# A change to a kernel

A Trainium2 kernel in raw Bass. Each change is traced through the code before it is run; then its result is given, and at the end why.

## The inputs

From the reference program:

~~~python
kernel_name = 'mk_decoder_postln_d1_seqx_r4_9d6765'
~~~

The reference program's inputs, by name, type and shape:

~~~text
x: float32 [16, 256, 256]
ctx_1024: float32 [16, 256, 256]
L0_attn_norm_w: float32 [256]
L0_attn_skip_w: float32 [512, 256]
L0_attn_in_w: float32 [512, 256]
L0_attn_conv_w: float32 [512, 1, 4]
L0_attn_conv_b: float32 [512]
L0_attn_Wd1: float32 [64, 512]
L0_attn_Wd2_w: float32 [512, 64]
L0_attn_Wd2_b: float32 [512]
L0_attn_WB: float32 [16, 512]
L0_attn_WC: float32 [16, 512]
L0_attn_A_log: float32 [512, 16]
L0_attn_W_D: float32 [512]
L0_attn_out_w: float32 [256, 512]
L0_xattn_Wq_w: float32 [256, 256]
L0_xattn_Wq_b: float32 [256]
L0_xattn_Wk_w: float32 [256, 256]
L0_xattn_Wk_b: float32 [256]
L0_xattn_Wv_w: float32 [256, 256]
L0_xattn_Wv_b: float32 [256]
L0_xattn_Wo_w: float32 [256, 256]
L0_xattn_Wo_b: float32 [256]
L0_ffn_gate_w: float32 [15, 256]
L0_ffn_fc1_w: float32 [15, 512, 256]
L0_ffn_fc1_b: float32 [15, 512]
L0_ffn_geglu_mult: float32 [15, 256]
L0_ffn_fc2_w: float32 [15, 256, 256]
L0_ffn_fc2_b: float32 [15, 256]
L0_ffn_s_fc1_w: float32 [1024, 256]
L0_ffn_s_fc1_b: float32 [1024]
L0_ffn_s_geglu_mult: float32 [512]
L0_ffn_s_fc2_w: float32 [256, 512]
L0_ffn_s_fc2_b: float32 [256]
~~~

## The kernel

This version passes the check below. Parts that the changes do not touch are left out, as marked.

~~~python
import numpy as np
import concourse.bass as bass
from concourse import mybir
from contextlib import ExitStack
F32 = mybir.dt.float32
BF16 = mybir.dt.bfloat16
ALU = mybir.AluOpType
ACT = mybir.ActivationFunctionType
AXX = mybir.AxisListType.X
P = 128
B, L, D = 16, 256, 256
T = B * L
TT = L // P
NT = T // P
DC = D // P
EI = 512
EC = EI // P
NS = 16
DD = 64
TAPS = 4
NBC = 2 * NS
MB = 4
EB = P // MB
NQ = NS // MB
JB = P // EB
ITERS = EC * NQ
POOL_HC = ((0, 2), (2,), (0, 2), (0,))
ZK = DD + NBC + 1
FAR = 1e20
A_LEAST = -1e-16
RING = 6
LEAD = RING // 2 - 1
HCS = 3
# ... lines 34 to 36 left out
FEC, FSC = FE // P, FS // P
# ... lines 38 to 45 left out
XW = D + 16
# ... lines 47 to 54 left out
class Chain:
    def __init__(self, eng, sem, base, per):
        self.eng, self.sem, self.base, self.per, self.n = eng, sem, base, per, 0
    def link(self, ins):
        self.n += 1
        ins.then_inc(self.sem, 1)
        self.eng.wait_ge(self.sem, self.base + self.n)
    def close(self):
        assert self.n == self.per, (self.n, self.per)
def mamba_phase(nc, dram, X, ident):
    with ExitStack() as ctx:
# ... lines 66 to 69 left out
        def sem(name):
            return ctx.enter_context(nc.semaphore(name))
        w_in = sb("w_in", [P, DC, EI])
        w_skip = sb("w_skip", [P, DC, EI])
        w_db = sb("w_db", [P, EC, DD + NBC])
        w_d2 = sb("w_d2", [ZK, EI])
        w_out = sb("w_out", [P, EC, D])
        norm_w = sb("norm_w", [P, DC])
        conv_w = sb("conv_w", [P, EC, TAPS])
        conv_b = sb("conv_b", [P, EC])
        w_D = sb("w_D", [P, EC])
        a_log = sb("a_log", [P, EC, NQ, JB])
        a_neg = sb("a_neg", [P, EC, NQ, JB])
        conv_diag = sb("conv_diag", [P, EC, TAPS, P])
        d_diag = sb("d_diag", [P, EC, P])
        sel = sb("sel", [P, EB])
        half_ident = sb("half_ident", [P, P])
        x_stats = sb("x_stats", [P, NT, 6])
        x_mv = sb("x_mv", [P, NT, 2])
        ms = sb("ms", [P, NT])
        rstd = sb("rstd", [P, NT])
        nt1 = sb("nt1", [P, NT])
        nt2 = sb("nt2", [P, NT])
# ... lines 93 to 95 left out
        skip_raw = sb("skip_raw", [P, EC, L])
        zcor = skip_raw
        u = [sb(f"u{j}", [P, EC, L]) for j in range(2)]
        skip = [sb(f"skip{j}", [P, EC, L]) for j in range(2)]
        db = sb("db", [ZK, L])
# ... lines 101 to 105 left out
        delta_n = [sb(f"delta_n{j}", [P, JB, 2, L]) for j in range(2)]
        dx_n = [sb(f"dx_n{j}", [P, JB, 2, L]) for j in range(2)]
        bc_n = [sb(f"bc_n{j}", [P, 2, NQ, L]) for j in range(2)]
        inject = sb("inject", [P, RING, JB, L])
        h_pool = sb("h_pool", [P, 2, JB, L])
        hc = sb("hc", [P, HCS, JB, L])
# ... lines 112 to 114 left out
        mv = sb("mv", [P, TT, 2])
        var, ln_var, r0, r1, r2, shift = (sb(n, [P, TT]) for n in ("var", "ln_var", "r0", "r1", "r2", "shift"))
        r3 = sb("r3", [P, TT])
        ps_h = [ps(f"ps_h{j}", [P, JB, L]) for j in range(2)]
        ps_y = [ps(f"ps_y{j}", [P, 2, L]) for j in range(2)]
# ... lines 120 to 129 stand in the diff
        f_db, f_db_sb, f_z, f_zabs, f_zexp, f_zln, f_zcor, f_sp, f_delta, f_dx = (
            sem("f_" + n) for n in ("db", "db_sb", "z", "zabs", "zexp", "zln", "zcor", "sp", "delta", "dx"))
        bc_saved, delta_saved, dx_saved = sem("bc_saved"), sem("delta_saved"), sem("dx_saved")
        bc_read = [sem(f"bc_read{j}") for j in range(2)]
        delta_dup = [sem(f"delta_dup{j}") for j in range(2)]
        dx_dup = [sem(f"dx_dup{j}") for j in range(2)]
        s_decay, s_inject, s_h, s_hc, s_hc_pool, s_sum, s_sum_pool = (
            sem("s_" + n) for n in ("decay", "inject", "h", "hc", "hc_pool", "sum", "sum_pool"))
        gated, out_done, row_step, root_step, x_made = (
            sem("t_" + n) for n in ("gated", "out", "row_step", "root_step", "x"))
# ... lines 140 to 142 left out
        def by_pool(k):
            c, nq = divmod(k % ITERS, NQ)
            return nq in POOL_HC[c]
        pool_upto = [0]
        for k in range(B * ITERS):
            pool_upto.append(pool_upto[-1] + by_pool(k))
        def hc_count(k):
# ... lines 150 to 170 stand in the diff
                sp.dma_start(X[:, part, 0:D], x_t[:, part, :]).then_inc(x_in, 16)
            sp.dma_start(w_out[:, :, :], dram["out_wT"].rearrange("(c p) d -> p c d", p=P)).then_inc(w_last, 16)
            def spread_bc(b):
                sp.wait_ge(f_db_sb, b + 1)
# ... lines 175 to 181 stand in the diff
                    sp.dma_start(bc_n[b % 2][m * EB:(m + 1) * EB, :, :, :].rearrange("p s q t -> p (s q t)"),
                                 bc_dram[b, m:m + 1, :].to_broadcast([EB, 2 * NQ * L])).then_inc(bc_read[b % 2], 16)
            def save_delta(b, hf):
                n = b * 2 + hf + 1
                sp.wait_ge(f_delta, n)
                sp.dma_start(dup_dram[b, 0, hf], delta[:, :, :].rearrange("p c t -> p (c t)")).then_inc(delta_saved, 16)
            def save_dx(b, hf):
                n = b * 2 + hf + 1
                sp.wait_ge(f_dx, n)
                sp.dma_start(dup_dram[b, 1, hf], dx[:, :, :].rearrange("p c t -> p (c t)")).then_inc(dx_saved, 16)
            def spread_delta(b, hf):
                if b >= 1:
                    sp.wait_ge(s_decay, (b - 1) * ITERS + (hf + 1) * ITERS // 2)
                sp.wait_ge(delta_saved, 16 * (b * 2 + hf + 1))
# ... lines 196 to 204 stand in the diff
                                 dup_dram[b, 1, hf].rearrange("(j e) r -> e j r", j=JB)).then_inc(dx_dup[hf], 16)
            for b in range(B):
# ... lines 207 to 214 stand in the diff
                spread_dx(b, 1)
        @block.gpsimd
        def _(g):
            nc.gpsimd.memset(xin[:, :, 0:TAPS - 1], 0.0).then_inc(pads_set, 1)
            nc.gpsimd.memset(delta[:, :, 0:1], FAR).then_inc(pads_set, 1)
            g.wait_ge(pads_set, 2)
            nc.gpsimd.memset(db[ZK - 1:ZK, :], 1.0).then_inc(pads_set, 1)
            def make_injects(p):
                if p >= B * ITERS // 2:
                    return
                b, i = divmod(2 * p, ITERS)
# ... lines 226 to 236 stand in the diff
                    bc_n[b % 2][:, 0, nq:nq + 2, None, :].to_broadcast([P, 2, JB, L]), ALU.mult).then_inc(s_inject, 1)
            def weigh(k):
                b, i = divmod(k, ITERS)
                n = pool_count(k)
                g.wait_ge(s_h, k + 1)
                nc.gpsimd.tensor_tensor(
                    h_pool[:, n % 2, :, :], h_pool[:, n % 2, :, :],
                    bc_n[b % 2][:, 1, i % NQ:i % NQ + 1, :].to_broadcast([P, JB, L]), ALU.mult).then_inc(s_hc_pool, 1)
            for p in range(LEAD):
                make_injects(p)
            for p in range(B * ITERS // 2):
# ... lines 248 to 252 left out
        def _(act):
            loads = ((norm_w[:, :], dram["norm_w"]),
                     (w_in[:, :, :], dram["in_wT"].rearrange("(c p) e -> p c e", p=P)),
                     (w_skip[:, :, :], dram["skip_wT"].rearrange("(c p) e -> p c e", p=P)),
                     (conv_b[:, :], dram["conv_b"]))
            for n, (dst, src) in enumerate(loads):
                act.dma_start(dst, src).then_inc(w_first if n < 2 else w_loaded, 16)
            act.preload_act_table_set(EXP_LN)
# ... lines 261 to 267 stand in the diff
                    act.wait_ge(f_tr, b)
                for s in range(TT):
                    t = b * TT + s
                    last = nc.scalar.activation(xn[:, s, :], X[:, t, 0:D], ACT.Copy, scale=rstd[:, t:t + 1])
                last.then_inc(f_xn, 1)
            def scale_xT(b):
                act.wait_ge(f_tr, b + 1)
                for c in range(DC):
                    last = nc.scalar.activation(xnT[:, c, :], ps_a[:, c, :], ACT.Copy, scale=norm_w[:, c:c + 1])
                last.then_inc(f_xnT, 1)
            def take_xin(b, hf):
                act.wait_ge(f_in, b * 2 + hf + 1)
                nc.scalar.activation(xin[:, hf * 2:hf * 2 + 2, TAPS - 1:], (ps_a if hf else ps_b)[:, :, :],
# ... lines 281 to 292 stand in the diff
                    if n % 2 == 0:
# ... lines 294 to 299 stand in the diff
                act.wait_ge(f_db, b + 1)
                if b >= 1:
                    act.wait_ge(bc_saved, 16 * b)
                nc.scalar.activation(db[0:DD + NBC, :], ps_a[0:DD + NBC, 0, :], ACT.Copy).then_inc(f_db_sb, 1)
            def softplus_exp(b, hf):
                at, src = slice(hf * 2, hf * 2 + 2), ps_b if hf else ps_a
# ... lines 306 to 309 left out
                nc.scalar.activation(zabs[:, at, :], src[:, :, :], ACT.Abs, scale=2.0).then_inc(f_zabs, 1)
                act.wait_ge(f_zabs, n)
                nc.scalar.activation(zexp[:, at, :], zabs[:, at, :], ACT.Exp, scale=-1.0).then_inc(f_zexp, 1)
            def softplus_log(b, hf):
                at, n = slice(hf * 2, hf * 2 + 2), b * 2 + hf + 1
# ... lines 315 to 320 left out
            def take_delta(b, hf):
                n = b * 2 + hf
                act.wait_ge(f_sp, n + 1)
                if n >= 1:
                    act.wait_ge(delta_saved, 16 * n)
                nc.scalar.activation(delta[:, :, 1:], (ps_b if hf else ps_a)[:, :, 1:], ACT.Copy).then_inc(f_delta, 1)
            def layernorm_root(b):
# ... lines 328 to 330 left out
                nc.scalar.activation(r0[:, :], ln_var[:, :], ACT.Exp, scale=-0.5).then_inc(root_step, 1)
            def normalize(b):
                act.wait_ge(row_step, row(b, SHIFT))
                for s in range(TT):
                    last = nc.scalar.activation(X[:, b * TT + s, 0:D], res[:, s, :], ACT.Identity,
                                                scale=r2[:, s:s + 1], bias=shift[:, s:s + 1])
                last.then_inc(x_made, 1)
            def make_decay(k):
                if k >= B * ITERS:
# ... lines 340 to 346 stand in the diff
                        act.wait_ge(s_h, k - 1)
                    else:
                        act.wait_ge(s_hc, hc_count(k - 2))
                for j in range(JB):
                    last = nc.scalar.activation(ps_h[k % 2][:, j, :], delta_n[c // 2][:, j, c % 2, :], ACT.Exp,
                                                scale=a_neg[:, c, nq, j:j + 1])
                last.then_inc(s_decay, 1)
# ... lines 354 to 368 stand in the diff
                softplus_exp(0, hf)
# ... lines 370 to 385 stand in the diff
                make_decay(k + 2)
                if front and i == 2:
                    silus(b + 1)
                if front and i == 4:
# ... lines 390 to 404 left out
                if entry and i in (14, 15):
                    take_skip(b + 2, i - 14)
                if tail and i == 13:
                    normalize(b - 1)
            layernorm_root(B - 1)
            normalize(B - 1)
            act.wait_ge(x_made, B)
        @block.vector
# ... lines 413 to 419 stand in the diff
                for t in range(part.start, part.stop):
                    last = nc.vector.bn_aggr(x_mv[:, t, :], x_stats[:, t, :])
                chain.link(last)
                chain.link(nc.vector.tensor_tensor(nt1[:, part], x_mv[:, part, 0], x_mv[:, part, 0], ALU.mult))
                chain.close()
# ... lines 425 to 431 stand in the diff
                chain.link(nc.vector.tensor_scalar(nt1[:, part], nt1[:, part], -0.5, 1.5, ALU.mult, ALU.add))
                chain.close()
                nc.vector.tensor_tensor(rstd[:, part], nt1[:, part], nt2[:, part], ALU.mult).then_inc(rstd_made, 1)
# ... lines 435 to 452 stand in the diff
                if n >= 1:
                    v.wait_ge(dx_saved, 16 * n)
                v.wait_ge(f_u, b * (EC + 1) + EC)
                nc.vector.tensor_tensor(dx[:, :, :], (ps_b if hf else ps_a)[:, :, :], u[b % 2][:, at, :],
# ... lines 457 to 463 stand in the diff
                        v.wait_ge(s_sum_pool, n - 2)
                    out = h_pool[:, n % 2, :, :]
                else:
                    out = ps_h[k % 2][:, :, :]
                nc.vector.tensor_tensor_scan(
                    out.rearrange("p j t -> p (j t)"), ps_h[k % 2][:, :, :].rearrange("p j t -> p (j t)"),
                    inject[:, k % RING, :, :].rearrange("p j t -> p (j t)"), 0.0, ALU.mult,
                    ALU.add).then_inc(s_h, 1)
            def weigh(k):
                b, i = divmod(k, ITERS)
                n = hc_count(k)
                if i < 2:
                    v.wait_ge(bc_read[b % 2], 16 * MB * (b // 2 + 1))
# ... lines 477 to 479 left out
                nc.vector.tensor_tensor(
                    hc[:, n % HCS, :, :], ps_h[k % 2][:, :, :],
                    bc_n[b % 2][:, 1, i % NQ:i % NQ + 1, :].to_broadcast([P, JB, L]), ALU.mult).then_inc(s_hc, 1)
            def gate(b, c):
                k = b * ITERS + c * NQ + NQ - 1
# ... lines 485 to 491 left out
            def residual(b):
# ... lines 493 to 495 left out
                nc.vector.scalar_tensor_tensor(res[:, :, :], X[:, b * TT:(b + 1) * TT, 0:D], 2.0, ps_y[1][:, :, :],
# ... lines 497 to 529 left out
                v.wait_ge(row_step, row(b, INV))
                for s in range(TT):
                    last = nc.vector.tensor_scalar(shift[:, s:s + 1], mv[:, s, 0:1], r2[:, s:s + 1], -1.0,
                                                   ALU.mult, ALU.mult)
                last.then_inc(row_step, 1)
# ... lines 535 to 541 stand in the diff
                if i % NQ == 2 and (i > 2 or b > 0):
                    gate(b if i > 2 else b - 1, i // NQ - 1 if i > 2 else EC - 1)
                if not by_pool(k):
                    weigh(k)
                if b > 0 and 5 <= i < 14 and rows[i - 5] is not None:
# ... lines 547 to 554 left out
        def _(pe):
            def transposes(b):
# ... lines 557 to 560 left out
                for c in range(DC):
                    for s in range(TT):
                        last = nc.tensor.transpose(ps_a[:, c, s * P:(s + 1) * P], xn[:, s, c * P:(c + 1) * P],
                                                   ident[:, :])
                last.then_inc(f_tr, 1)
            def project(dst, w, hf, done):
                for c in range(2):
                    at = (hf * 2 + c) * P
                    for k in range(DC):
                        last = nc.tensor.matmul(dst[:, c, :], w[:, k, at:at + P], xnT[:, k, :],
                                                start=(k == 0), stop=(k == DC - 1))
                last.then_inc(done, 1)
            def project_in(b, hf):
                pe.wait_ge(f_xnT, b + 1)
                if hf == 0 and b >= 1:
                    pe.wait_ge(f_delta, b * 2)
                    pe.wait_ge(f_dx, b * 2)
# ... lines 578 to 587 stand in the diff
                if n % 2:
                    last.then_inc(f_conv, 1)
            def project_db(b):
                pe.wait_ge(f_u, b * (EC + 1) + EC)
                for k in range(EC):
                    last = nc.tensor.matmul(ps_a[0:DD + NBC, 0, :], w_db[:, k, :], u[b % 2][:, k, :],
                                            start=(k == 0), stop=(k == EC - 1))
                last.then_inc(f_db, 1)
            def half_z(b, hf):
                pe.wait_ge(f_db_sb, b + 1)
                for c in range(2):
                    at = (hf * 2 + c) * P
                    last = nc.tensor.matmul((ps_b if hf else ps_a)[:, c, :], w_d2[:, at:at + P], db[:, :],
                                            start=(c == 0), stop=False, skip_group_check=True)
                last.then_inc(f_z, 1)
            def add_softplus(b, hf):
                n, at, dst = b * 2 + hf + 1, slice(hf * 2, hf * 2 + 2), ps_b if hf else ps_a
                pe.wait_ge(f_zln, n)
                for w, part in ((half_ident, zabs), (ident, zexp), (ident, zln)):
                    nc.tensor.matmul(dst[:, :, :], w[:, :], part[:, at, :], start=False, stop=False,
                                     skip_group_check=True)
                pe.wait_ge(f_zcor, n * 2)
                nc.tensor.matmul(dst[:, :, :], ident[:, :], zcor[:, at, :], start=False, stop=True,
                                 skip_group_check=True).then_inc(f_sp, 1)
            def add_input(b, c):
# ... lines 613 to 617 left out
                for j in range(JB):
                    nc.tensor.matmul(ps_y[c % 2][j * EB:(j + 1) * EB, 0, :], d_diag[:, c, j * EB:(j + 1) * EB],
                                     u[b % 2][:, c, :], start=True, stop=False)
            def add_state(b, c, nq, stop):
                k = b * ITERS + c * NQ + nq
                if by_pool(k):
                    n = pool_count(k)
                    pe.wait_ge(s_hc_pool, n)
                    part, done = h_pool[:, n % 2, :, :], s_sum_pool
                else:
                    n = hc_count(k)
                    pe.wait_ge(s_hc, n)
                    part, done = hc[:, n % HCS, :, :], s_sum
                for j in range(JB):
                    last = nc.tensor.matmul(ps_y[c % 2][j * EB:(j + 1) * EB, 0, :], sel[:, :], part[:, j, :],
                                            start=False, stop=stop)
                last.then_inc(done, 1)
            def sums(b, i):
                c, nq = divmod(i, NQ)
# ... lines 637 to 649 left out
            def project_out(b):
                pe.wait_ge(w_last, 16)
                pe.wait_ge(gated, (b + 1) * EC)
                for s in range(TT):
                    for k in range(EC):
                        last = nc.tensor.matmul(ps_y[1][:, s, :], y_gated[:, k, s * P:(s + 1) * P], w_out[:, k, :],
# ... lines 656 to 676 stand in the diff
            for hf in range(2):
                project_skip(1, hf)
            conv(1, 0)
            for k in range(B * ITERS):
                b, i = divmod(k, ITERS)
# ... lines 682 to 694 left out
                if front and i in (7, 9):
                    add_softplus(b + 1, (i - 7) // 2)
# ... lines 697 to 700 left out
                if entry and i in (13, 14):
                    project_skip(b + 2, i - 13)
# ... lines 703 to 719 left out
class RouteTable:
    def __init__(self, nc, ctx):
        def sb(name, shape, dt=F32):
            return ctx.enter_context(nc.sbuf_tensor(name, shape, dt))
        self.logits = sb("logits", [P, NT, 16])
        self.top = sb("top", [P, NT, 8])
        self.top_i = sb("top_i", [P, NT, 8], mybir.dt.uint32)
        self.region, self.next_row = sb("region", [P, NE]), sb("next_row", [P, 2, NE])
EARLY = 0
class SharedExpert:
    def __init__(self, nc, X, ident, ffn, xT, gate, act_T, ps_x, ps_u, ps_g, ps_y, signals):
        self.nc, self.X, self.ident, self.ffn = nc, X, ident, ffn
# ... lines 732 to 739 left out
    def rows(self, b):
        return self.X[:, b * TT:(b + 1) * TT, 0:D]
# ... lines 742 to 752 left out
    def add_bias(self, v, b):
        v.wait_ge(self.turned, b + 1)
        self.nc.vector.tensor_tensor(self.rows(b), self.rows(b),
                                     self.ffn.b_down[:, :].unsqueeze(1).to_broadcast([P, TT, D]),
# ... lines 757 to 771 left out
    def transposes(self, pe, b):
        if b >= 1:
            pe.wait_ge(self.xT_made, b)
        for c in range(DC):
            for s in range(TT):
                last = self.nc.tensor.transpose(self.ps_x[:, c, s * P:(s + 1) * P],
                                                self.X[:, b * TT + s, c * P:(c + 1) * P], self.ident[:, :])
        last.then_inc(self.turned, 1)
    def up(self, dst, b, at, done):
        for c in range(FSC):
            for k in range(DC):
                last = self.nc.tensor.matmul(dst[c], self.ffn.up[:, k, at + c * P:at + (c + 1) * P],
                                             self.xT[b % 2][:, k, :], start=(k == 0), stop=(k == DC - 1))
        last.then_inc(done, 1)
# ... lines 786 to 803 left out
def attention_phase(nc, dram, X, ident, ffn, table, slots_dram):
    with ExitStack() as ctx:
# ... lines 806 to 809 left out
        def sem(name):
            return ctx.enter_context(nc.semaphore(name))
# ... lines 812 to 841 left out
        iota_e, row_code = sb("iota_e", [P, NE]), sb("row_code", [P, NT, TOPK])
# ... lines 843 to 848 left out
        slot_of = sb("slot_of", [P, TOPK, NT], mybir.dt.uint32)
# ... lines 850 to 853 left out
        turn_got, w_got, pads_set = sem("turn_got"), sem("w_got"), sem("a_pads_set")
        ctx_in = [sem(f"ctx_in{j}") for j in range(CTX)]
        k_saved, q_saved = sem("k_saved"), sem("q_saved")
        qk_in, n_in = [sem(f"qk_in{c}") for c in range(DC)], [sem(f"n_in{c}") for c in range(DC)]
        pool_chain, kr_made, k_split, q_split, n_split = (
            sem("a_" + n) for n in ("pool_chain", "kr_made", "k_split", "q_split", "n_split"))
        p_k, p_tr, p_q, p_v, p_n, p_w, p_x2, p_l = (
            sem("p_" + n) for n in ("k", "tr", "q", "v", "n", "w", "x2", "l"))
        h_s, h_max, h_t, h_exp, h_pv = (sem("h_" + n) for n in ("s", "max", "t", "exp", "pv"))
        kb_made, roped, q_made, v_made, n_made, sum_step, o_made = (
            sem("a_" + n) for n in ("kb_made", "roped", "q_made", "v_made", "n_made", "sum_step", "o_made"))
        row_step, root_step, x2_made, logits_made = (
            sem("a_" + n) for n in ("row_step", "root_step", "x2_made", "logits_made"))
        ffn_in, down_in = sem("ffn_in"), sem("down_in")
        scaled, late_got = (sem("ffn_" + n) for n in ("scaled", "late_got"))
        route_in, route_step, counted, sent = (sem("r_" + n) for n in ("in", "step", "counted", "sent"))
# ... lines 870 to 891 left out
        late_loads = ((wv[:, :, :], dram["WvT"].rearrange("(c p) e -> p c e", p=P)),
                      (wo[:, :, :], dram["WoT"].rearrange("(c p) e -> p c e", p=P)),
                      (bv[:, :], dram["bv"].to_broadcast([P, D])),
                      (bo[:, :], dram["bo"].to_broadcast([PARTS, D])))
# ... lines 896 to 898 left out
        ffn_loads = ((ffn.fill[:, :], dram["fill"]),
                     (ffn.up[:, :, :], dram["s_fc1T"].rearrange("(c p) e -> p c e", p=P)),
                     (ffn.b_up[:, :], dram["s_fc1_b"]),
                     (ffn.b_down[:, :], dram["s_fc2_b"].to_broadcast([P, D])),
                     (ffn.router[:, :, :], dram["gateT"].rearrange("(c p) e -> p c e", p=P)))
        route_loads = ((tri[:, :], dram["tri"]), (iota_e[:, :], dram["iota"][0:1, 0:NE].to_broadcast([P, NE])),
                       (row_code[:, :, :], dram["row_code"]),
                       (table.region[:, :], dram["region"].to_broadcast([P, NE])),
                       (table.next_row[:, 0, :], dram["region"].to_broadcast([P, NE])))
# ... lines 908 to 913 left out
        def _(sp):
# ... lines 915 to 919 left out
            def save_parts(b, made, parts, to, saved):
                sp.wait_ge(made, b + 1)
                sp.dma_start(to[b], parts[:, :, :, :].rearrange("p c a t -> p (c a t)")).then_inc(saved, 16)
            def stack(b, c, to, of, saved, order):
# ... lines 924 to 927 left out
                for i, part in enumerate(order):
                    sp.dma_start(to[b % 2][i * DK:(i + 1) * DK, c * HC:(c + 1) * HC, :],
# ... lines 930 to 936 left out
            for dst, src in turn_loads:
                sp.dma_start(dst, src).then_inc(turn_got, 16)
            for dst, src in loads:
                sp.dma_start(dst, src).then_inc(w_got, 16)
            load_ctx(1)
            for dst, src in late_loads:
                sp.dma_start(dst, src).then_inc(late_got, 16)
            for b in range(2, CTX):
                load_ctx(b)
            sp.wait_ge(pads_set, PADS)
            for q in range(2):
                sp.dma_start(Ks[q][SR:SR + PARTS, :, :].rearrange("a h t -> a (h t)").rearrange("a (n t) -> a n t", t=P),
                             ones_bf[0:PARTS, None, :].to_broadcast([PARTS, NH * L // P, P])).then_inc(late_got, 16)
# ... lines 950 to 993 left out
        def _(g):
# ... lines 995 to 1010 left out
            def split(value, parts, done):
# ... lines 1012 to 1015 left out
                nc.gpsimd.tensor_copy(parts[2], value).then_inc(done, 1)
# ... lines 1017 to 1038 left out
            def scale_shared():
                g.wait_ge(down_in, 16 * len(down_loads))
                nc.gpsimd.tensor_tensor(ffn.down[:, :, :], ffn.down[:, :, :],
                                        ffn.factor[:, :].unsqueeze(2).to_broadcast([P, FSC, D]),
                                        ALU.mult).then_inc(scaled, 1)
            def scale_expert(e):
                nc.gpsimd.tensor_tensor(ffn.e_down[:, e, :, :], ffn.e_down[:, e, :, :],
                                        ffn.e_factor[:, e, :].unsqueeze(2).to_broadcast([P, FEC, D]),
                                        ALU.mult).then_inc(scaled, 1)
            def scatter(b, j):
                if j == 0:
                    g.wait_ge(route_step, routed(b, SLOTS))
                for t in range(b * TT, (b + 1) * TT):
                    g.indirect_dma_start(
                        out=slots_dram, out_offset=bass.IndirectOffsetOnAxis(ap=slot_of[:, j, t:t + 1], axis=0),
                        in_=X[:, t, :], in_offset=None).then_inc(sent, 16)
# ... lines 1055 to 1083 left out
            g.wait_ge(sent, 16 * NT * TOPK)
        @block.scalar
        def _(act):
            act.preload_act_table_set(EXP_LN)
            def exps(b, h):
# ... lines 1089 to 1092 left out
                nc.scalar.activation(expT[:, h % (2 * HG), :, :], ps_t[h % 2][:, :, :], ACT.Exp).then_inc(h_exp, 1)
# ... lines 1094 to 1107 left out
            def layernorm_root(b):
# ... lines 1109 to 1111 left out
                nc.scalar.activation(r0[:, :], ln_var[:, :], ACT.Exp, scale=-0.5).then_inc(root_step, 1)
# ... lines 1113 to 1133 left out
            later = [(dst, src, route_in) for dst, src in route_loads]
            later += [(dst, src, ffn_in) for dst, src in ffn_loads] + [(dst, src, down_in) for dst, src in down_loads]
            act.wait_ge(w_got, 16 * len(loads) + 1)
            for b in ROUNDS:
                for h in range(NH):
                    if real(b):
                        exps(b, h)
                    if real(b) and later and h % 3 == 1:
                        dst, src, got = later.pop(0)
                        act.dma_start(dst, src).then_inc(got, 16)
# ... lines 1144 to 1165 left out
        def _(v):
            def set_pads():
                for q in range(2):
                    nc.vector.memset(V[q][:, :, :, :], 0.0).then_inc(pads_set, 1)
                nc.vector.tensor_copy(ident_bf[:, :], ident[:, :]).then_inc(pads_set, 1)
                nc.vector.memset(ones_bf[:, :], 1.0).then_inc(pads_set, 1)
                nc.vector.memset(X[:, :, D + NE:XW], 0.0).then_inc(pads_set, 1)
                v.wait_ge(pads_set, PADS - 2)
                for q in range(2):
                    nc.vector.memset(V[q][:, :, :, DK:DK + 1], 1.0).then_inc(pads_set, 1)
            def split_q(b):
# ... lines 1177 to 1179 left out
                chain = Chain(v, pads_set, PADS + b * 4, 4)
# ... lines 1181 to 1221 left out
            def scale_heads(b):
                v.wait_ge(sum_step, b * 3 + 2)
                for c in range(DC):
                    pair = slice(c * 2, c * 2 + 2)
                    last = nc.vector.tensor_tensor(
                        packed[:, c, :].rearrange("p (k g d) -> p k g d", g=2, d=DK),
                        sums[:, pair, :].rearrange("p g (k d) -> p k g d", d=32)[:, :, :, 0:DK],
                        inv[:, :].rearrange("p (g k) -> p k g", g=HG)[:, :, pair].unsqueeze(3).to_broadcast(
# ... lines 1230 to 1237 left out
            def split_bo():
                v.wait_ge(late_got, LATE)
                chain = Chain(v, pads_set, PADS + BY_VECTOR * 4, 8)
# ... lines 1241 to 1248 left out
                nc.vector.tensor_copy(bo_parts[:, :], bo_rest[:, :]).then_inc(pads_set, 1)
# ... lines 1250 to 1422 left out
        def _(pe):
            def project(dst, w, src, done):
                for c in range(DC):
                    for k in range(DC):
                        last = nc.tensor.matmul(dst[:, c, :], w[:, k, c * P:(c + 1) * P], src[:, k, :],
                                                start=(k == 0), stop=(k == DC - 1))
                last.then_inc(done, 1)
# ... lines 1430 to 1488 left out
            def project_out(b, s):
                if s == 0:
                    pe.wait_ge(o_made, b + 1)
                if b == 0:
                    pe.wait_ge(pads_set, PADS + BY_VECTOR * 4 + 9)
# ... lines 1494 to 1527 left out
            for b in ROUNDS:
                for h in range(NH):
# ... lines 1530 to 1568 left out
                    if real(b + 1) and h == (11 if b == -1 else 10):
                        if b == -1:
                            pe.wait_ge(pads_set, PADS)
# ... lines 1572 to 1613 left out
def feed_forward_phase(nc, dram, X, ident, ffn, signals, table, weights, lane, slots_dram, y_dram, out):
    with ExitStack() as ctx:
# ... lines 1616 to 1619 left out
        def sem(name):
            return ctx.enter_context(nc.semaphore(name))
        half = B // 2
        R, AHEAD = 4, 2
# ... lines 1624 to 1656 left out
        var, root, r0, r1, r2, shift = (moments[:, 8 + j, :] for j in range(6))
# ... lines 1658 to 1660 left out
        ps_h = [ps_uh[:, 2 * j:2 * j + 2, :].rearrange("p c t -> p (c t)") for j in range(2)]
        ps_y = [ps_yy[j][:, 0, :] for j in range(2)]
        ps_x = [ps_gx[:, 2 * j, :].rearrange("p (c t) -> p c t", c=DC) for j in range(2)]
        ps_a = [ps_aa[j][:, 0, :].rearrange("p (c t) -> p c t", c=FEC) for j in range(2)]
# ... lines 1665 to 1668 left out
        w_in, rows_in, table_step, chain_s, lanes_turned = (
            sem("c_" + n) for n in ("w_in", "rows_in", "table_step", "chain", "lanes"))
        SHIFTED, TABLES_MADE, TABLES_TAKEN = 1, 2, 4
        x_in = [sem(f"e_x_in{j}") for j in range(R)]
        y_out = [sem(f"e_y_out{j}") for j in range(R)]
        e_rows = sem("e_rows")
        e_tr, e_xT, e_h, e_hid, e_gate, e_act, e_ta, e_aT, e_yp, e_y = (
            sem("e_" + n) for n in ("tr", "xT", "h", "hid", "gate", "act", "ta", "aT", "yp", "y"))
        rows_got = [sem(f"d_got{r}") for r in range(half)]
        mixed, settled, var_made, root_made, scale_made, normed, stored = (
            sem("d_" + n) for n in ("mixed", "settled", "var_made", "root_made", "scale_made", "normed", "stored"))
# ... lines 1680 to 1696 left out
        def _(sp):
            w1_v = dram["fc1T"].rearrange("e (c p) f -> p e c f", p=P)
            for dst, src in loads:
                sp.dma_start(dst, src).then_inc(rows_in, 16)
            for e in range(NE):
                sp.dma_start(w1[:, e, :, :], w1_v[:, e, :, :]).then_inc(w_in, 16)
                sp.dma_start(b1[:, e, :], dram["fc1_b"][e:e + 1, :].to_broadcast([P, 2 * FE])).then_inc(w_in, 16)
                sp.dma_start(b2[:, e, :], dram["fc2_b"][e:e + 1, :].to_broadcast([P, D])).then_inc(w_in, 16)
# ... lines 1705 to 1709 left out
            def load_x(t, j):
                at = sp.value_load(tile_of[0:1, bass.ds(t, 1)], min_val=0,
                                   max_val=NE * REGION + SPARE_TILES - 1)
                sp.dma_start(xg[j % R][:, :].unsqueeze(1), slot_v[:, bass.ds(at, 1), :]).then_inc(x_in[j % R], 16)
# ... lines 1714 to 1738 left out
            for a, z in GROUPS:
                sp.wait_ge(normed, z)
                sp.dma_start(o[:, a:z, :], X[:, a:z, 0:D]).then_inc(stored, 16)
            sp.wait_ge(stored, 16 * len(GROUPS))
        @block.gpsimd
        def _(g):
            def find_rows(t):
                at = t % ROWS
                e = expert(g, t)
                g.wait_ge(x_in[t % R], 16 * (t // R + 1))
# ... lines 1749 to 1768 left out
        def _(act):
# ... lines 1770 to 1775 left out
            def take_a(t, j):
                act.wait_ge(e_ta, t + 1)
                nc.scalar.activation(aT[j % 2], ps_a[j % 2], ACT.Copy).then_inc(e_aT, 1)
# ... lines 1779 to 1785 left out
            def take_root(i):
                a, z = GROUPS[i]
                act.wait_ge(var_made, i + 1)
                nc.scalar.activation(root[:, a:z], var[:, a:z], ACT.Sqrt).then_inc(root_made, 1)
# ... lines 1790 to 1797 left out
            nc.scalar.activation(top_e, top_f, ACT.Exp).then_inc(root_made, 1)
# ... lines 1799 to 1839 left out
        def _(v):
# ... lines 1841 to 1863 left out
            def make_weights():
                v.wait_ge(root_made, 1)
# ... lines 1866 to 1914 left out
            def settle(b):
# ... lines 1916 to 1918 left out
                for s in range(TT):
                    t = b * TT + s
                    nc.vector.bn_stats(stats[:, t, :], X[:, t, 0:D]).then_inc(settled, 1)
# ... lines 1922 to 1928 left out
            def make_scale(i):
                a, z = GROUPS[i]
                v.wait_ge(root_made, i + 2)
# ... lines 1932 to 2011 left out
        def _(pe):
            def turn_x(t, round_, j):
                pe.wait_ge(x_in[j], round_ * 16 + 16)
# ... lines 2015 to 2087 left out
def load_consts(nc, dram, ident):
    with nc.semaphore("ident_in") as got, nc.Block() as block:
# ... lines 2090 to 2093 left out
def build(nc, dram, out):
# ... lines 2095 to 2097 left out
    with ExitStack() as ctx:
# ... lines 2099 to 2101 left out
        X = sb("X", [P, NT, XW])
# ... lines 2103 to 2159 left out
    dram = {k: nc.dram_tensor(f"in_{k}", a.shape, _mybir.dt.from_np(a.dtype), kind="ExternalInput").ap()
            for k, a in arrays.items()}
# ... lines 2162 to 2165 left out
~~~

## The check

Each version is built for the chip and then run in the instruction-level simulator with its race detector on. The run must end, and the outputs must be finite and agree with the reference within bounds. A version can fail by a data race, a semaphore race, a deadlock, NaN or inf, wrong values, a read of memory that it has not written, or a refusal by the build. The simulator fills memory that was never written with NaN and refuses most reads of bytes that still belong to an earlier tile.

## Change 1, to the kernel above

~~~diff
--- before.py
+++ after.py
@@ -120,10 +120,11 @@
         ps_a, ps_b = ps("ps_a", [P, 2, L]), ps("ps_b", [P, 2, L])
         dup_dram = nc.dram_tensor("dup_rows", (B, 2, 2, P, 2 * L), F32, kind="Internal").ap()
         bc_dram = nc.dram_tensor("bc_rows", (B, MB, 2 * NQ * L), F32, kind="Internal").ap()
-        x_first, x_in, w_first, w_loaded, w_last = (
-            sem(n) for n in ("x_first", "x_in", "w_first", "w_loaded", "w_last"))
-        diag_made, rstd_made, ms_made, root_made, exp_a, a_made, pads_set, init_chain = (
-            sem(n) for n in ("diag_made", "rstd_made", "ms_made", "root_made", "exp_a", "a_made", "pads_set",
+        x_first, x_next, x_in, w_first, w_loaded, w_last = (
+            sem(n) for n in ("x_first", "x_next", "x_in", "w_first", "w_loaded", "w_last"))
+        delta_first, dx_first = sem("delta_first"), sem("dx_first")
+        diag_made, rstd_made, ms_made, root_made, pads_set, init_chain = (
+            sem(n) for n in ("diag_made", "rstd_made", "ms_made", "root_made", "pads_set",
                              "init_chain"))
         f_xn, f_tr, f_xnT, f_in, f_xin, f_skip, f_skip_raw, f_conv, f_u = (
             sem("f_" + n) for n in ("xn", "tr", "xnT", "in", "xin", "skip", "skip_raw", "conv", "u"))
@@ -150,21 +151,29 @@
             return k + 1 - pool_upto[k + 1]
         def pool_count(k):
             return pool_upto[k + 1]
+        DIAG, W_D2, A_MADE, BQ_SCALED = range(1, 5)
+        EXP_A = 3
+        def roots_at(n):
+            return n * 2 + (n > 0)
+        def inject_count(k):
+            return 1 if k == 0 else k // 2 + 2
         block = ctx.enter_context(nc.Block())
         CONV_ORDER = (2, 3, 0, 1)
-        FIRST, REST = slice(0, NT // 4), slice(NT // 4, NT)
-        W_LATER = 8
+        FIRST, NEXT, REST = slice(0, TT), slice(TT, NT // 4), slice(NT // 4, NT)
+        W_FIRST, W_LATER = 4, 7
         @block.sync
         def _(sp):
             x_t = dram["x"].rearrange("b (s p) d -> p (b s) d", p=P)
             sp.dma_start(X[:, FIRST, 0:D], x_t[:, FIRST, :]).then_inc(x_first, 16)
-            for dst, src in ((conv_w[:, :, :], dram["conv_w"]),
-                             (w_D[:, :], dram["W_D"]),
-                             (w_db[:, :, :], dram["db_wT"].rearrange("(c p) r -> p c r", p=P)),
-                             (w_d2[:, :], dram["Wd2T"]),
+            for dst, src in ((conv_w[:, :, :], dram["conv_w"]), (w_D[:, :], dram["W_D"])):
+                sp.dma_start(dst, src).then_inc(w_first, 16)
+            for dst, src in ((w_db[:, :, :], dram["db_wT"].rearrange("(c p) r -> p c r", p=P)),
+                             (w_d2[0:ZK - 1, :], dram["Wd2T"][0:ZK - 1, :]),
+                             (w_d2[ZK - 1:ZK, :], dram["Wd2T"][ZK - 1:ZK, :]),
                              (a_log[:, :, :, :], dram["A_log"]),
                              (sel[:, :], dram["sel"])):
                 sp.dma_start(dst, src).then_inc(w_loaded, 16)
+            sp.dma_start(X[:, NEXT, 0:D], x_t[:, NEXT, :]).then_inc(x_next, 16)
             sp.wait_ge(w_loaded, 16 * W_LATER)
             for q in range(1, 4):
                 part = slice(q * NT // 4, (q + 1) * NT // 4)
@@ -175,7 +184,7 @@
                 sp.dma_start(bc_dram[b].rearrange("m (r t) -> (m r) t", t=L), db[DD:DD + NBC, :]).then_inc(bc_saved, 16)
                 sp.wait_ge(bc_saved, 16 * (b + 1))
                 if b >= 2:
-                    sp.wait_ge(s_inject, (b - 1) * ITERS // 2)
+                    sp.wait_ge(s_inject, inject_count((b - 1) * ITERS - 1))
                     sp.wait_ge(s_hc, hc_count((b - 1) * ITERS - 1))
                     sp.wait_ge(s_hc_pool, pool_count((b - 1) * ITERS - 1))
                 for m in range(MB):
@@ -196,9 +205,14 @@
                 for m in range(MB):
                     sp.dma_start(delta_n[hf][m * EB:(m + 1) * EB, :, :, :].rearrange("p j c t -> p j (c t)"),
                                  dup_dram[b, 0, hf].rearrange("(j e) r -> e j r", j=JB)).then_inc(delta_dup[hf], 16)
+            def spread_chunk(to, which, c, done):
+                for m in range(MB):
+                    sp.dma_start(to[m * EB:(m + 1) * EB, :, c, :],
+                                 dup_dram[0, which, 0].rearrange("(j e) r -> e j r", j=JB)[:, :, c * L:(c + 1) * L]
+                                 ).then_inc(done, 16)
             def spread_dx(b, hf):
                 if b >= 1:
-                    sp.wait_ge(s_inject, ((b - 1) * ITERS + (hf + 1) * ITERS // 2) // 2)
+                    sp.wait_ge(s_inject, inject_count((b - 1) * ITERS + (hf + 1) * ITERS // 2 - 1))
                 sp.wait_ge(dx_saved, 16 * (b * 2 + hf + 1))
                 for m in range(MB):
                     sp.dma_start(dx_n[hf][m * EB:(m + 1) * EB, :, :, :].rearrange("p j c t -> p j (c t)"),
@@ -207,8 +221,16 @@
                 spread_bc(b)
                 save_delta(b, 0)
                 save_dx(b, 0)
-                spread_delta(b, 0)
-                spread_dx(b, 0)
+                if b == 0:
+                    sp.wait_ge(delta_saved, 16)
+                    spread_chunk(delta_n[0], 0, 0, delta_first)
+                    sp.wait_ge(dx_saved, 16)
+                    spread_chunk(dx_n[0], 1, 0, dx_first)
+                    spread_chunk(delta_n[0], 0, 1, delta_dup[0])
+                    spread_chunk(dx_n[0], 1, 1, dx_dup[0])
+                else:
+                    spread_delta(b, 0)
+                    spread_dx(b, 0)
                 save_delta(b, 1)
                 save_dx(b, 1)
                 spread_delta(b, 1)
@@ -226,11 +248,19 @@
                 c, nq = divmod(i, NQ)
                 if i == 0:
                     g.wait_ge(bc_read[b % 2], 16 * MB * (b // 2 + 1))
-                if i % (ITERS // 2) == 0:
+                if p == 0:
+                    g.wait_ge(dx_first, 16 * MB)
+                elif i % (ITERS // 2) == 0 or p == NQ // 2:
                     g.wait_ge(dx_dup[c // 2], 16 * MB * (b + 1))
                 if 2 * p >= RING:
                     g.wait_ge(s_h, 2 * p - RING + 2)
                 at = 2 * p % RING
+                if p == 0:
+                    for n in range(2):
+                        nc.gpsimd.tensor_tensor(inject[:, n, :, :], dx_n[0][:, :, 0, :],
+                                                bc_n[0][:, 0, n:n + 1, :].to_broadcast([P, JB, L]),
+                                                ALU.mult).then_inc(s_inject, 1)
+                    return
                 nc.gpsimd.tensor_tensor(
                     inject[:, at:at + 2, :, :],
                     dx_n[c // 2][:, None, :, c % 2, :].to_broadcast([P, 2, JB, L]),
@@ -261,7 +291,7 @@
             def root(part, n):
                 act.wait_ge(ms_made, n + 1)
                 nc.scalar.activation(nt2[:, part], ms[:, part], ACT.Ln).then_inc(root_made, 1)
-                act.wait_ge(root_made, n * 2 + 1)
+                act.wait_ge(root_made, roots_at(n) + 1)
                 nc.scalar.activation(nt2[:, part], nt2[:, part], ACT.Exp, scale=-0.5).then_inc(root_made, 1)
             def norm_x(b):
                 if b >= 1:
@@ -281,12 +311,14 @@
                                      ACT.Copy).then_inc(f_xin, 1)
             def take_skip(b, hf):
                 act.wait_ge(f_skip, b * 2 + hf + 1)
-                nc.scalar.activation(skip_raw[:, hf * 2:hf * 2 + 2, :], (ps_a if hf else ps_b)[:, :, :],
+                src = ps_h[0][:, hf * 2:hf * 2 + 2, :] if b == 0 else (ps_a if hf else ps_b)[:, :, :]
+                nc.scalar.activation(skip_raw[:, hf * 2:hf * 2 + 2, :], src,
                                      ACT.Copy).then_inc(f_skip_raw, 1)
             def silus(b):
                 q = b % 2
                 act.preload_act_table_set("silu_and_others")
-                act.wait_ge(f_skip_raw, b * 2 + 2)
+                if b >= 1:
+                    act.wait_ge(f_skip_raw, b * 2 + 2)
                 if b >= 2:
                     act.wait_ge(gated, (b - 1) * EC)
                 for n, c in enumerate(CONV_ORDER):
@@ -294,6 +326,9 @@
                         act.wait_ge(f_conv, b * 2 + n // 2 + 1)
                     nc.scalar.activation(u[q][:, c, :], (ps_b if c // 2 else ps_a)[:, c % 2, :], ACT.Silu,
                                          bias=conv_b[:, c:c + 1]).then_inc(f_u, 1)
+                if b == 0:
+                    take_skip(0, 1)
+                    act.wait_ge(f_skip_raw, 2)
                 nc.scalar.activation(skip[q][:, :, :], skip_raw[:, :, :], ACT.Silu).then_inc(f_u, 1)
                 act.preload_act_table_set(EXP_LN)
             def take_db(b):
@@ -340,7 +375,9 @@
                     return
                 b, i = divmod(k, ITERS)
                 c, nq = divmod(i, NQ)
-                if i % (ITERS // 2) == 0:
+                if k == 0:
+                    act.wait_ge(delta_first, 16 * MB)
+                elif i % (ITERS // 2) == 0 or k == NQ:
                     act.wait_ge(delta_dup[c // 2], 16 * MB * (b + 1))
                 if k >= 2:
                     if by_pool(k - 2):
@@ -354,15 +391,16 @@
             root(FIRST, 0)
             act.wait_ge(rstd_made, 1)
             norm_x(0)
-            act.wait_ge(w_first, 16 * 2)
+            act.wait_ge(w_first, 16 * W_FIRST)
             scale_xT(0)
             act.wait_ge(w_loaded, 16 * W_LATER)
-            nc.scalar.activation(a_neg[:, :, :, :], a_log[:, :, :, :], ACT.Exp).then_inc(exp_a, 1)
+            nc.scalar.activation(a_neg[:, :, :, :], a_log[:, :, :, :], ACT.Exp).then_inc(root_made, 1)
             for hf in range(2):
                 take_xin(0, hf)
-            for hf in range(2):
-                take_skip(0, hf)
+            take_skip(0, 0)
+            root(NEXT, 1)
             silus(0)
+            act.wait_ge(rstd_made, 2)
             norm_x(1)
             take_db(0)
             for hf in range(2):
@@ -370,16 +408,17 @@
                 softplus_log(0, hf)
             take_delta(0, 0)
             take_delta(0, 1)
-            root(REST, 1)
+            root(REST, 2)
             scale_xT(1)
-            act.wait_ge(a_made, 1)
+            act.wait_ge(diag_made, A_MADE)
+            act.wait_ge(f_skip_raw, 2)
             make_decay(0)
             make_decay(1)
             for hf in range(2):
                 take_xin(1, hf)
             for hf in range(2):
                 take_skip(1, hf)
-            act.wait_ge(rstd_made, 2)
+            act.wait_ge(rstd_made, 3)
             for k in range(B * ITERS):
                 b, i = divmod(k, ITERS)
                 front, entry, tail = b < B - 1, b < B - 2, b > 0
@@ -413,7 +452,7 @@
         def _(v):
             def mean_square(part, n):
                 chain = Chain(v, init_chain, n * 6, 3)
-                v.wait_ge(x_in if n else x_first, 16 * 3 if n else 16)
+                v.wait_ge((x_first, x_next, x_in)[n], 16 * 3 if n == 2 else 16)
                 for t in range(part.start, part.stop):
                     last = nc.vector.bn_stats(x_stats[:, t, :], X[:, t, 0:D])
                 chain.link(last)
@@ -425,7 +464,7 @@
                 nc.vector.scalar_tensor_tensor(ms[:, part], nt1[:, part], EPS, x_mv[:, part, 1],
                                                ALU.add, ALU.add).then_inc(ms_made, 1)
             def refine(part, n):
-                v.wait_ge(root_made, n * 2 + 2)
+                v.wait_ge(root_made, roots_at(n) + 2)
                 chain = Chain(v, init_chain, n * 6 + 3, 3)
                 chain.link(nc.vector.tensor_tensor(nt1[:, part], nt2[:, part], nt2[:, part], ALU.mult))
                 chain.link(nc.vector.tensor_tensor(nt1[:, part], nt1[:, part], ms[:, part], ALU.mult))
@@ -435,18 +474,21 @@
             mean_square(FIRST, 0)
             refine(FIRST, 0)
             nc.vector.tensor_scalar(half_ident[:, :], ident[:, :], 0.5, None, ALU.mult)
-            v.wait_ge(w_loaded, 16 * W_LATER)
-            nc.vector.tensor_scalar(w_d2[:, :], w_d2[:, :], 0.5, None, ALU.mult)
+            v.wait_ge(w_first, 16 * W_FIRST)
             for c in range(EC):
                 for k in range(TAPS):
                     nc.vector.tensor_scalar(conv_diag[:, c, k, :], ident[:, :], conv_w[:, c, k:k + 1], None,
                                             ALU.mult)
                 last = nc.vector.tensor_scalar(d_diag[:, c, :], ident[:, :], w_D[:, c:c + 1], None, ALU.mult)
             last.then_inc(diag_made, 1)
-            v.wait_ge(exp_a, 1)
+            v.wait_ge(w_loaded, 16 * W_LATER)
+            nc.vector.tensor_scalar(w_d2[:, :], w_d2[:, :], 0.5, None, ALU.mult).then_inc(diag_made, 1)
+            v.wait_ge(root_made, EXP_A)
             nc.vector.tensor_scalar(a_neg[:, :, :, :], a_neg[:, :, :, :], -1.0, A_LEAST, ALU.mult,
-                                    ALU.min).then_inc(a_made, 1)
-            mean_square(REST, 1)
+                                    ALU.min).then_inc(diag_made, 1)
+            mean_square(NEXT, 1)
+            refine(NEXT, 1)
+            mean_square(REST, 2)
             def make_dx(b, hf):
                 n, at = b * 2 + hf, slice(hf * 2, hf * 2 + 2)
                 v.wait_ge(f_delta, n + 1)
@@ -457,7 +499,7 @@
                                         ALU.mult).then_inc(f_dx, 1)
             def scan(k):
                 v.wait_ge(s_decay, k + 1)
-                v.wait_ge(s_inject, k // 2 + 1)
+                v.wait_ge(s_inject, inject_count(k))
                 n = pool_count(k)
                 if by_pool(k):
                     if n > 2:
@@ -535,7 +577,7 @@
             rows = (residual, row_stats, row_mean, row_var, None, square_root, newton, row_scale, row_shift)
             make_dx(0, 0)
             make_dx(0, 1)
-            refine(REST, 1)
+            refine(REST, 2)
             for k in range(B * ITERS):
                 b, i = divmod(k, ITERS)
                 scan(k)
@@ -578,10 +620,13 @@
                 project(ps_a if hf else ps_b, w_in, hf, f_in)
             def project_skip(b, hf):
                 pe.wait_ge(f_xin, b * 2 + hf + 1)
-                project(ps_a if hf else ps_b, w_skip, hf, f_skip)
+                project(ps_h[0][:, hf * 2:hf * 2 + 2, :] if b == 0 else ps_a if hf else ps_b, w_skip, hf, f_skip)
             def conv(b, n):
                 c = CONV_ORDER[n]
-                pe.wait_ge(f_skip_raw, b * 2 + n // 2 + 1)
+                if b == 0:
+                    pe.wait_ge(f_xin, 2)
+                else:
+                    pe.wait_ge(f_skip_raw, b * 2 + n // 2 + 1)
                 for k in range(TAPS):
                     last = nc.tensor.matmul((ps_b if c // 2 else ps_a)[:, c % 2, :], conv_diag[:, c, k, :],
                                             xin[:, c, k:k + L], start=(k == 0), stop=(k == TAPS - 1))
@@ -656,21 +701,22 @@
                                                 start=(k == 0), stop=(k == EC - 1))
                 last.then_inc(out_done, 1)
             transposes(0)
-            pe.wait_ge(w_first, 16 * 2)
+            pe.wait_ge(w_first, 16 * W_FIRST)
             for hf in range(2):
                 project_in(0, hf)
             pe.wait_ge(w_loaded, 16 * W_LATER)
-            for hf in range(2):
-                project_skip(0, hf)
-            pe.wait_ge(diag_made, 1)
+            project_skip(0, 0)
+            pe.wait_ge(diag_made, DIAG)
             pe.wait_ge(pads_set, 3)
             for n in range(EC):
                 conv(0, n)
+            project_skip(0, 1)
             project_db(0)
+            pe.wait_ge(diag_made, W_D2)
             for hf in range(2):
                 half_z(0, hf)
-            for hf in range(2):
-                add_softplus(0, hf)
+            add_softplus(0, 0)
+            add_softplus(0, 1)
             transposes(1)
             for hf in range(2):
                 project_in(1, hf)
~~~

### Trace

1. The diff, hunk by hunk.
- Semaphores: adds `x_next`, `delta_first`, `dx_first`; drops `exp_a`, `a_made`.
- Helpers: constants 1..4 for `diag_made`, `EXP_A = 3`, `roots_at`, `inject_count`; slices FIRST 0..2, NEXT 2..8, REST 8..32; `W_FIRST, W_LATER = 4, 7`.
- SP: load regrouping, `w_d2` loaded in two pieces, NEXT load; batch 0's first half spread by chunk `c` into `delta_n[0]`, `dx_n[0]`; `s_inject` thresholds.
- Pool: `make_injects(0)` becomes two instructions.
- ACT: `take_skip(0, hf)` reads `ps_h[0]`; `take_skip(0, 1)` moves into `silus(0)`; three roots; `make_decay` waits.
- DVE: diagonals before the `w_d2` scaling; three mean-square groups.
- PE: `project_skip(0, hf)` writes `ps_h[0]`; `conv(0, n)` waits on `f_xin`; the second skip projection follows the convolutions.

2. Load counts. `w_first` receives norm_w and w_in from ACT (`n < 2`), conv_w and w_D from SP: 4, equal to `W_FIRST`. `w_loaded` receives w_skip and conv_b, then w_db, two w_d2 pieces, a_log and sel: 7, equal to `W_LATER`. ZK = 64+32+1 = 97, so the pieces cover rows 0..95 and 96. Every wait asks for the full total, so no partial mixture of DMAs can satisfy it. DVE waits `w_first` before conv_w and w_D, and `w_loaded` before w_d2. PE waits `w_loaded` before w_skip, w_db, sel. Closed.

3. `root_made` is incremented by ACT only. In ACT order: root(FIRST) 1, 2; the `a_neg` Exp 3; root(NEXT) 4, 5; root(REST) 6, 7. `roots_at` gives 0, 3, 5. The inner waits are 1, 4, 6 and refine's waits are 2, 5, 7. `EXP_A` is 3. Each value has one possible source, since the Trainium skill describes the ScalarE queue as strict FIFO.

4. `diag_made` is incremented by DVE only: d_diag 1, w_d2 2, a_neg 3. PE waits DIAG 1 before the convolutions and W_D2 2 before `half_z`. ACT waits A_MADE 3 before `make_decay(0)`. BQ_SCALED is never used. `half_ident` precedes increment 1 on the DVE queue.

5. Mean-square groups. DVE runs mean 0, refine 0, mean 1, refine 1, mean 2, refine 2. Chain bases `n * 6` and `n * 6 + 3` are 0, 3, 6, 9, 12, 15, with three links each, so they meet without a gap. Inputs: `(x_first, x_next, x_in)[n]`, thresholds 16, 16, 48; `x_in` takes three DMAs of eight tiles, covering REST.
`norm_x(1)` reads tiles 2 and 3 after `rstd_made >= 2`. The main loop starts after `rstd_made >= 3`, so all later tiles are ready.

6. Could root(NEXT) deadlock? ACT waits `ms_made >= 2` after `take_skip(0, 0)`. DVE reaches mean_square(NEXT) after `root_made >= 3`, already posted by ACT's earlier Exp, and after `x_next`, which SP issues before its own `w_loaded` wait. PE supplies `f_skip` 1 after `f_xin` 1, issued by ACT earlier. No cycle. refine(NEXT) precedes mean_square(REST), so `rstd_made` 2 does not depend on `x_in`.

7. PSUM use by the skip projection. EB = 32, JB = 4, so `ps_h[0]` is 4 x 256 fp32 = 4 KiB, two banks. hf 0 takes rows 0..1 (first bank), hf 1 rows 2..3 (second). Within one bank the two column groups run one after the other, so the second `start` clears bits of a group already finished; the Trainium skill's PSUM page says it clears bits, not data.
ACT reads the first half after `f_skip >= 1` while PE may write the other bank. The second is read after `f_skip >= 2`.

8. Does `make_decay(0)` overwrite `ps_h[0]` too early? PE's last write is covered by `f_skip` 2, and ACT's reads by `act.wait_ge(f_skip_raw, 2)` directly before it. Closed by that wait.

9. `conv(0, n)` writes ps_b for c = 2, 3, then ps_a. These held project_in results read by `take_xin`; `pe.wait_ge(f_xin, 2)` covers both reads and both xin halves, and `pads_set` 3 covers the pads. The old `f_skip_raw` wait protected the skip data in the same banks, now elsewhere. `f_conv` posts after n = 1 and 3; ACT reads ps_b while PE writes ps_a, different banks.

10. `silus(0)`: four Silu outputs take `f_u` to 4, then `take_skip(0, 1)` waits `f_skip` 2. PE issues project_skip(0, 1) after four convolutions and before `project_db`, needing only `f_xin` 2, so it does not wait on ACT's later work. `project_db` overwrites ps_a after `f_u >= 4`. The skip Silu waits `f_skip_raw` 2 and takes `f_u` to 5 as before. Root's Ln and Exp precede the silu table preload.

11. Is `xnT` overwritten while project_skip(0, 1) reads it? `scale_xT(1)` waits `f_tr >= 2`, posted by transposes(1), later in PE program order; matmuls complete in order per the Trainium skill's TensorE page. Closed.

12. Chunk spreads. The source view is [32, 4, 512] cut to [32, 4, 256]; the destination is [32, 4, 256] at column block c. Rows map by `(j e)` as in the full spread. `delta_saved` 16 and `dx_saved` 16 precede the reads, with no second save yet issued.
`delta_first` and `dx_first` reach 64 and `delta_dup[0]`, `dx_dup[0]` also reach 64 for b = 0, so later thresholds 64 * (b + 1) are unchanged. Decay k = 0..3 reads c = 0; k = 4 waits `delta_dup[0]`; k = 8 waits `delta_dup[1]`. Injects p = 0, 1 read c = 0; p = 2 waits `dx_dup[0]`. The c = 1 DMA runs beside c = 0 reads, but bytes at j*512 + c*256 are disjoint.
Batch 1's spread_delta waits `s_decay >= 8`, so the k = 4 wait has already passed.

13. `s_inject`: p = 0 posts 1, 2; p = 1 posts 3; p = 7 posts 9. `inject_count` gives 1, 2, 3, 3 for k = 0..3, 5 for k = 7, 9 for k = 15; the last k = 255 needs 129, equal to 128 + 1. spread_dx(1, 0) waits 5, after p = 3, the last reader of `dx_n[0]`. spread_bc(2) waits 9. The new Pool operands are all [P, JB, L] in SBUF, with the broadcast shaped as in `weigh`; `bc_read[0]` is waited before.

14. SP order for b = 0: `f_db_sb`, `f_delta` 1, `f_dx` 1, chunks, then the second half. DVE's make_dx(0, 1) waits `dx_saved` 16, issued before the chunk DMAs. ACT's take_delta(0, 1) waits `delta_saved` 16. DVE's preceding mean_square(REST) needs only `x_in`. ACT's root(REST) follows the deltas, and DVE's refine(REST) follows make_dx; both advance.

15. Weighing. The guards outside the hunks that are left out, such as those of `transposes(b)`, keep their positions. The riskiest access is the skip projection borrowing `ps_h[0]`; `act.wait_ge(f_skip_raw, 2)` before `make_decay(0)` closes it. The next is the interleaved `delta_n[0]` chunk write, closed by disjoint bytes and the k = 4 wait. No fault was found; the forecast is a pass.

Verdict before the run: it passes the check (chance of passing: 90 in 100).

### Result

The version passed the check. It also gave the right result on a Trainium2 chip.

## Why change 1 passed

A near version failed with a semaphore race:

~~~text
SemaphoreRace: Activation (I-1335) waits for semaphore $140 delta_dup0 >= 64, which can be met by SP (I-95) (incremented it to 16), SP (I-96) (incremented it to 32), SP (I-97) (incremented it to 48), SP (I-98) (incremented it to 64) and also by SP (I-97) (incremented it to 48), SP (I-98) (incremented it to 64), SP (I-104) (incremented it to 80), SP (I-105) (incremented it to 96): on hardware the wait may pass after either.
~~~

From that version to this one (the hunks that bear on the fault; 9 others are left out):

~~~diff
--- before.py
+++ after.py
@@ -121,8 +121,9 @@
         dup_dram = nc.dram_tensor("dup_rows", (B, 2, 2, P, 2 * L), F32, kind="Internal").ap()
         bc_dram = nc.dram_tensor("bc_rows", (B, MB, 2 * NQ * L), F32, kind="Internal").ap()
-        x_first, x_next, x_in, w_first, w_conv, w_loaded, w_last = (
-            sem(n) for n in ("x_first", "x_next", "x_in", "w_first", "w_conv", "w_loaded", "w_last"))
-        diag_made, rstd_made, ms_made, root_made, exp_a, a_made, pads_set, init_chain = (
-            sem(n) for n in ("diag_made", "rstd_made", "ms_made", "root_made", "exp_a", "a_made", "pads_set",
+        x_first, x_next, x_in, w_first, w_loaded, w_last = (
+            sem(n) for n in ("x_first", "x_next", "x_in", "w_first", "w_loaded", "w_last"))
+        delta_first, dx_first = sem("delta_first"), sem("dx_first")
+        diag_made, rstd_made, ms_made, root_made, pads_set, init_chain = (
+            sem(n) for n in ("diag_made", "rstd_made", "ms_made", "root_made", "pads_set",
                              "init_chain"))
         f_xn, f_tr, f_xnT, f_in, f_xin, f_skip, f_skip_raw, f_conv, f_u = (
@@ -151,12 +152,14 @@
         def pool_count(k):
             return pool_upto[k + 1]
+        DIAG, W_D2, A_MADE, BQ_SCALED = range(1, 5)
+        EXP_A = 3
+        def roots_at(n):
+            return n * 2 + (n > 0)
         def inject_count(k):
             return 1 if k == 0 else k // 2 + 2
-        def spread_at(b, c):
-            return 16 * MB * (b + 1 + (c < 2 and (b > 0 or c == 1)))
         block = ctx.enter_context(nc.Block())
         CONV_ORDER = (2, 3, 0, 1)
         FIRST, NEXT, REST = slice(0, TT), slice(TT, NT // 4), slice(NT // 4, NT)
-        W_CONV, W_LATER = 2, 7
+        W_FIRST, W_LATER = 4, 7
         @block.sync
         def _(sp):
@@ -221,7 +224,7 @@
                 if b == 0:
                     sp.wait_ge(delta_saved, 16)
-                    spread_chunk(delta_n[0], 0, 0, delta_dup[0])
+                    spread_chunk(delta_n[0], 0, 0, delta_first)
                     sp.wait_ge(dx_saved, 16)
-                    spread_chunk(dx_n[0], 1, 0, dx_dup[0])
+                    spread_chunk(dx_n[0], 1, 0, dx_first)
                     spread_chunk(delta_n[0], 0, 1, delta_dup[0])
                     spread_chunk(dx_n[0], 1, 1, dx_dup[0])
@@ -246,6 +249,8 @@
                 if i == 0:
                     g.wait_ge(bc_read[b % 2], 16 * MB * (b // 2 + 1))
-                if i % (ITERS // 2) == 0 or p == NQ // 2:
-                    g.wait_ge(dx_dup[c // 2], spread_at(b, c))
+                if p == 0:
+                    g.wait_ge(dx_first, 16 * MB)
+                elif i % (ITERS // 2) == 0 or p == NQ // 2:
+                    g.wait_ge(dx_dup[c // 2], 16 * MB * (b + 1))
                 if 2 * p >= RING:
                     g.wait_ge(s_h, 2 * p - RING + 2)
@@ -371,6 +376,8 @@
                 b, i = divmod(k, ITERS)
                 c, nq = divmod(i, NQ)
-                if i % (ITERS // 2) == 0 or k == NQ:
-                    act.wait_ge(delta_dup[c // 2], spread_at(b, c))
+                if k == 0:
+                    act.wait_ge(delta_first, 16 * MB)
+                elif i % (ITERS // 2) == 0 or k == NQ:
+                    act.wait_ge(delta_dup[c // 2], 16 * MB * (b + 1))
                 if k >= 2:
                     if by_pool(k - 2):
~~~

The easiest place to break was batch 0's split spread: `delta_n[0]` is filled by two groups of four DMAs, and nothing makes SP wait for the first group before it issues the second.

The near version counted both groups on `delta_dup[0]`. Its `spread_at(0, 0)` gave 64 for chunk 0 and `spread_at(0, 1)` gave 128 for chunk 1. The message says that `delta_dup0 >= 64` could be met by I-95 to I-98, or by I-97, I-98, I-104 and I-105. The last two are likely chunk 1's DMAs. So `make_decay(0)` could read chunk 0 rows that had not landed. That is the Trainium skill's DMA rule: with two DMAs in flight on one semaphore, early completions of the later one fill the count.

Here chunk 0 has `delta_first`, and `act.wait_ge(delta_first, 16 * MB)` is its full total. Only chunk 1 brings `delta_dup[0]` to 64 before `k == NQ` waits for it. Batch 1's spread first waits `s_decay` at 8, after that wait. `dx_first` and `dx_dup[0]` do the same for Pool; batch 1's spread waits `s_inject` at 5, after p = 2's wait. The message does not name the near version's dx sharing.

The trace in hindsight. The forecast was right. Step 12 decided it: it puts the first chunks on `delta_first` and `dx_first` at 64, keeps later thresholds at 64 * (b + 1), and sets batch 1's `s_decay` wait of 8 after the k = 4 wait. Step 13 supplies the dx half with `s_inject` at 5. Step 15 ranks the borrowed `ps_h[0]` as riskiest, while the near version broke at the shared spread semaphore, which step 12 also covers. Step 15 also rests on left-out guards, such as those of `transposes(b)`; the pass settles that for the simulator, and the reported chip run gave the right result.

To carry over. When one DMA spread is split so that its first part can be consumed early, check that each part in flight has its own semaphore or a wait between the parts, and that the next refill of a semaphore is issued only after the previous wait on it has passed or after the increments that this wait counts have landed.
